# A change to a kernel

A Trainium2 kernel in raw Bass. Each change is traced through the code before it is run; then its result is given, and at the end why.

## The inputs

The reference program's inputs, by name, type and shape:

~~~text
L0_attn_x: float32 [2, 1024, 512]
L0_attn_Wq: float32 [512, 512]
L0_attn_Wk: float32 [128, 512]
L0_attn_Wv: float32 [128, 512]
L0_attn_Wo: float32 [512, 512]
L0_ffn_gate_w: float32 [512, 8]
L0_ffn_sw1: float32 [512, 704]
L0_ffn_sw2: float32 [704, 512]
L0_ffn_sw3: float32 [512, 704]
L0_ffn_rw1: float32 [8, 512, 352]
L0_ffn_rw2: float32 [8, 352, 512]
L0_ffn_rw3: float32 [8, 512, 352]
~~~

## The kernel

This version passes the check below.

~~~python
import numpy as np
import concourse.bass as bass
from concourse import mybir
P = 128
B, S, D = 2, 1024, 512
TOK = B * S
NT = TOK // P
DC = D // P
GRP = 512
NG = TOK // GRP
TPG = GRP // P
F, E, N_SHARED = 352, 8, 2
FS = F * N_SHARED
HID = FS + E * F
NCH = -(-HID // P)
SUPER = 4
NSUP = NCH // SUPER
SHARED_ONLY = FS // P
WCOL = 2 * D + D
NH, NKV = 16, 4
HD = D // NH
REP = NH // NKV
QT = S // P
SCALE = float(HD) ** -0.5
EPS = 1e-5
RSQRT_BITS = float(0x5F3759DF)
STK = 3 * HD
ROWS = STK + 2
VCOL = 2 * HD + 1
RING = 5
PBUF = 4
LAG = 4
F32 = mybir.dt.float32
F32R = mybir.dt.float32r
BF16 = mybir.dt.bfloat16
I32 = mybir.dt.int32
ALU = mybir.AluOpType
ACT = mybir.ActivationFunctionType
AX = mybir.AxisListType
def ACTIVATION(e, *args, **kw):
    return e.activation(*args, **kw)
def BN_AGGR(e, *args, **kw):
    return e.bn_aggr(*args, **kw)
def BN_STATS(e, *args, **kw):
    return e.bn_stats(*args, **kw)
def MATCH_REPLACE(e, *args, **kw):
    return e.match_replace(*args, **kw)
def MATMUL(e, *args, **kw):
    return e.matmul(*args, **kw)
def MAX(e, *args, **kw):
    return e.max(*args, **kw)
def MEMSET(e, *args, **kw):
    return e.memset(*args, **kw)
def RECIPROCAL(e, *args, **kw):
    return e.reciprocal(*args, **kw)
def SCALAR_TENSOR_TENSOR(e, *args, **kw):
    return e.scalar_tensor_tensor(*args, **kw)
def TENSOR_COPY(e, *args, **kw):
    return e.tensor_copy(*args, **kw)
def TENSOR_REDUCE(e, *args, **kw):
    return e.tensor_reduce(*args, **kw)
def TENSOR_SCALAR(e, *args, **kw):
    return e.tensor_scalar(*args, **kw)
def TENSOR_TENSOR(e, *args, **kw):
    return e.tensor_tensor(*args, **kw)
def TRANSPOSE(e, *args, **kw):
    return e.transpose(*args, **kw)
class Queue:
    def __init__(self, nc, ctx, name):
        self.sem = ctx.enter_context(nc.semaphore(f"{name}_done"))
        self.todo, self.count, self.seen = [], 0, {}
    def do(self, instruction, *args, tick=True, **kw):
        if tick:
            self.count += 1
            self.todo.append(lambda e: instruction(e, *args, **kw).then_inc(self.sem, 1))
        else:
            self.todo.append(lambda e: instruction(e, *args, **kw))
        return (self.sem, self.count) if tick else None
    def wait(self, *events):
        for event in events:
            if event is None:
                continue
            sem, value = event
            if self.seen.get(id(sem), 0) < value:
                self.seen[id(sem)] = value
                self.todo.append(lambda e, s=sem, v=value: e.wait_ge(s, v))
    def last(self):
        return (self.sem, self.count)
    def emit(self, engine):
        for step in self.todo:
            step(engine)
class Landing:
    def __init__(self, nc, ctx, name):
        self.sem, self.count = ctx.enter_context(nc.semaphore(name)), 0
    def start(self, queue, out, in_):
        self.count += 16
        queue.todo.append(lambda e: e.dma_start(out, in_).then_inc(self.sem, 16))
        return (self.sem, self.count)
def macaron(nc, ctx, x, ffn_w, gate_w, wqkv, wo, sel, rope, ident, comb, out):
    def place(name, shape, dt, at):
        at = -(-at // 32) * 32
        end = at + int(np.prod(shape[1:])) * (2 if dt == BF16 else 4)
        assert end <= nc.sbuf_usable_end, (name, end - nc.sbuf_usable_end)
        return nc.alloc_sbuf_tensor_at(name, list(shape), dt, offset=at), end
    QKV = D + 2 * NKV * HD
    x_at = -(-nc.sbuf_base // 64) * 64
    X, at = place("X", (P, NT, D), F32, x_at)
    identf, at = place("identf", (P, P), F32, at)
    identb, at = place("identb", (P, P), BF16, at)
    combS, at = place("combS", (VCOL, HD + 1), F32, at)
    mv, at = place("mv", (P, NT, 2), F32, at)
    stats, at = place("stats", (P, 2, 6), F32, at)
    rstd, at = place("rstd", (P, NT), F32, at)
    ve, at = place("ve", (P, NT), F32, at)
    nwt, at = place("nwt", (P, NT), F32, at)
    xt_at = -(-at // 32) * 32
    xTh, at = place("xTh", (P, B, DC, S), F32R, xt_at)
    xTl, at = place("xTl", (P, B, DC, S), F32R, at)
    xn_at = at
    xn, at = place("xn", (P, 2, D), F32, at)
    arena = at
    raw, at = place("raw", (P, WCOL), F32, arena)
    W, at = place("W", (P, RING, 2, WCOL), F32R, at)
    silu, at = place("silu", (P, 2, GRP), F32, at)
    hid, at = place("hid", (P, 2, GRP), F32, at)
    hidh, at = place("hidh", (P, 2, GRP), F32R, at)
    hidl, at = place("hidl", (P, 2, GRP), F32R, at)
    selS, at = place("selS", (P, NCH * P), BF16, at)
    cwT, at = place("cwT", (P, TOK), BF16, at)
    gf, at = place("gf", (P, DC, E), F32, at)
    gw, at = place("gw", (P, DC, VCOL), F32R, at)
    LT, at = place("LT", (P, GRP), F32, at)
    l16, at = place("l16", (P, NT, 2 * E), F32, at)
    r16, at = place("r16", (P, NT, 2 * E), F32, at)
    m8, at = place("m8", (P, NT, 8), F32, at)
    rmx, at = place("rmx", (P, NT), F32, at)
    rsm, at = place("rsm", (P, NT), F32, at)
    cw, at = place("cw", (P, NT, E), F32, at)
    cwb, at = place("cwb", (P, NT, P), BF16, at)
    KS, at = place("KS", (P, B, NKV, S), F32R, arena)
    V, at = place("V", (P, NT, NKV, VCOL), F32R, at)
    Wqkv, at = place("Wqkv", (P, 2, DC, QKV), F32R, at)
    qtok, at = place("qtok", (P, NT, D), F32, at)
    qtok_at = at - NT * D * 4
    OT, at = place("OT", (P, GRP), F32, at)
    wraw, _ = place("wraw", (P, DC, QKV), F32, qtok_at + (NT // 2) * D * 4)
    assert DC * QKV <= (NT // 2) * D
    qka, at = place("qka", (P, 2, NH + NKV, HD), F32, x_at)
    qkr, at = place("qkr", (P, 2, NH + NKV, HD), F32, at)
    kst, at = place("kst", (P, 2, NKV, STK), F32, at)
    ropeS, at = place("ropeS", (P, QT, 2, HD), F32, at)
    assert at <= x_at + 2 * TPG * D * 4
    Ph, at = place("Ph", (P, PBUF, 2 * GRP), F32R, x_at)
    Pl, at = place("Pl", (P, PBUF, 2 * GRP), F32R, at)
    assert at <= x_at + NT * D * 4
    TS, _ = place("TS", (P, 2, REP, STK), F32, xn_at)
    quarter = DC * S * 4
    QS = [place(f"QS{i}", (P, REP, S), F32R, xt_at + quarter * (0, 2, 1)[i])[0] for i in range(3)]
    PT, at = place("PT", (P, 3, 2 * GRP), F32, xt_at + 3 * quarter)
    nm, at = place("nm", (P, 3 * REP, 2 * QT), F32, at)
    nmf, at = place("nmf", (P, 3 * REP, QT), F32, at)
    MT, at = place("MT", (2 * QT, 2, P), F32, at)
    rL, at = place("rL", (P, 2, TPG), F32, at)
    assert at <= xn_at
    Wo, at = place("Wo", (P, 2, DC, D), F32R, arena + WCOL * 4 * (1 + 2 * (RING - 1)))
    woraw, at = place("woraw", (P, D), F32, at)
    assert at <= qtok_at
    PS = ctx.enter_context(nc.psum_tensor("PS", [P, 8, GRP], F32))
    x_home = nc.dram_tensor("x_home", (TOK, D), F32, kind="Internal").ap()
    pe, act, dve, pool, sp = (Queue(nc, ctx, n) for n in ("pe", "act", "dve", "pool", "sp"))
    in_id, in_comb, in_gate, in_sel, in_rope = (Landing(nc, ctx, n) for n in
                                                ("in_id", "in_comb", "in_gate", "in_sel", "in_rope"))
    in_raw = Landing(nc, ctx, "in_raw")
    in_wqkv = [Landing(nc, ctx, f"in_wqkv{c}") for c in range(DC)]
    in_wo = [Landing(nc, ctx, f"in_wo{c}") for c in range(3)]
    in_x = [Landing(nc, ctx, f"in_x{g}") for g in range(NG)]
    in_m = [Landing(nc, ctx, f"in_m{i}") for i in range(3 * REP)]
    out_home = [Landing(nc, ctx, f"out_home{g}") for g in range(NG)]
    out_x = [Landing(nc, ctx, f"out_x{g}") for g in range(NG)]
    bank_free = [None] * 8
    def mm3(dst, lh, ll, rh, rl, first, last):
        pe.do(MATMUL, dst, lh, rh, start=first, stop=False, tick=False)
        pe.do(MATMUL, dst, lh, rl, start=False, stop=False, tick=False)
        return pe.do(MATMUL, dst, ll, rh, start=False, stop=last, tick=last)
    def group_rows(dram, g):
        return dram[g * GRP:(g + 1) * GRP, :].rearrange("(t p) d -> p t d", p=P)
    def group_of_X(g):
        return X[:, g * TPG:(g + 1) * TPG, :]
    def tile_columns(t):
        return t // QT, slice((t % QT) * P, (t % QT + 1) * P)
    id_in = in_id.start(sp, identf[:], ident)
    X_ready = [in_x[g].start(sp, group_of_X(g), group_rows(x, g)) for g in range(NG)]
    comb_in = in_comb.start(sp, combS[:], comb)
    dve.wait(id_in)
    identb_ready = dve.do(TENSOR_COPY, identb[:], identf[:])
    def to_columns(t, src, src_ready, bank):
        b, cols = tile_columns(t)
        pe.wait(src_ready, bank_free[bank], id_in)
        for c in range(DC):
            turned = pe.do(TRANSPOSE, PS[:, bank, c * P:(c + 1) * P], src[:, c * P:(c + 1) * P], identf[:],
                           tick=(c == DC - 1))
        tile = PS[:, bank, :].rearrange("p (c n) -> p c n", c=DC)
        act.wait(turned)
        hi = act.do(ACTIVATION, xTh[:, b, :, cols], tile, ACT.Copy)
        dve.wait(turned, hi)
        lo = dve.do(TENSOR_TENSOR, xTl[:, b, :, cols], tile, xTh[:, b, :, cols], ALU.subtract)
        bank_free[bank] = lo
        return turned, lo
    xn_free = [None, None]
    def layer_norm(g, ready, banks):
        ts = slice(g * TPG, (g + 1) * TPG)
        tiles = range(g * TPG, (g + 1) * TPG)
        dve.wait(X_ready[g])
        st = [None, None]
        for t in tiles:
            if t == tiles[TPG // 2]:
                yield
            st[t % 2] = dve.do(BN_STATS, stats[:, t % 2, :], X[:, t, :])
            dve.wait(st[t % 2])
            done = dve.do(BN_AGGR, mv[:, t, :], stats[:, t % 2, :])
        dve.wait(done)
        r = dve.do(TENSOR_SCALAR, ve[:, ts], mv[:, ts, 1], EPS, None, ALU.add)
        dve.wait(r)
        r = dve.do(TENSOR_SCALAR, rstd[:, ts].bitcast(I32), ve[:, ts].bitcast(I32), -0.5, RSQRT_BITS,
                   ALU.mult, ALU.add)
        for step in range(4):
            if step == 2:
                yield
            for p, q in ((rstd, rstd), (nwt, ve)):
                dve.wait(r)
                r = dve.do(TENSOR_TENSOR, nwt[:, ts], p[:, ts], q[:, ts], ALU.mult)
            dve.wait(r)
            r = dve.do(TENSOR_SCALAR, nwt[:, ts], nwt[:, ts], -0.5, 1.5, ALU.mult, ALU.add)
            dve.wait(r)
            r = dve.do(TENSOR_TENSOR, rstd[:, ts], rstd[:, ts], nwt[:, ts], ALU.mult)
        dve.wait(r)
        waiting = None
        for t in tiles:
            dve.wait(xn_free[t % 2])
            n = dve.do(TENSOR_SCALAR, xn[:, t % 2, :], X[:, t, :], mv[:, t, 0:1], rstd[:, t:t + 1],
                       ALU.subtract, ALU.mult)
            if waiting:
                yield
                xn_free[waiting[0] % 2], _ = to_columns(*waiting, banks[waiting[0] % len(banks)])
            waiting = (t, xn[:, t % 2, :], n)
        yield
        xn_free[t % 2], ready[g] = to_columns(*waiting, banks[t % len(banks)])
    def finish(steps):
        for _ in steps:
            pass
    def ffn(x_ready, norm, arena_free, before_group, after_group):
        w_ready, w_free, raw_free = [None] * NCH, [None] * RING, [None]
        def weights(k):
            sp.wait(raw_free[0])
            got = in_raw.start(sp, raw[:], ffn_w[k])
            s = k % RING
            pool.wait(got, w_free[s])
            hi = pool.do(TENSOR_COPY, W[:, s, 0, :], raw[:])
            pool.wait(hi)
            raw_free[0] = w_ready[k] = pool.do(TENSOR_TENSOR, W[:, s, 1, :], raw[:], W[:, s, 0, :], ALU.subtract)
        for k in range(RING - 1):
            weights(k)
        yield
        sp.wait(*arena_free())
        pool.wait(*arena_free())
        got_gate = in_gate.start(sp, gf[:], gate_w)
        got_sel = in_sel.start(sp, selS[:], sel)
        weights(RING - 1)
        pool.wait(got_gate)
        z = pool.do(MEMSET, gw[:].bitcast(F32), 0.0)
        pool.wait(z)
        hi = pool.do(TENSOR_COPY, gw[:, :, 0:E], gf[:])
        pool.wait(hi)
        gate_ready = pool.do(TENSOR_TENSOR, gw[:, :, HD + 1:HD + 1 + E], gf[:], gw[:, :, 0:E], ALU.subtract)
        pad_ready = pool.do(MEMSET, l16[:], -1.0)
        z = pool.do(MEMSET, cwb[:], 0.0)
        pool.wait(z)
        ones_ready = pool.do(MEMSET, cwb[:, :, 3 * E:3 * E + 1], 1.0)
        cw_ready, lt_free = [None] * NG, [None]
        BG = 7
        def router(g):
            ts, gb, gs = slice(g * TPG, (g + 1) * TPG), g * GRP // S, slice(g * GRP % S, g * GRP % S + GRP)
            pe.wait(gate_ready, x_ready[g], bank_free[BG])
            for d in range(DC):
                for part in (xTh, xTl):
                    r = pe.do(MATMUL, PS[0:VCOL, BG, :], gw[:, d, :], part[:, gb, d, gs],
                              start=(d == 0 and part is xTh), stop=(d == DC - 1 and part is xTl))
            act.wait(r, lt_free[0])
            bank_free[BG] = r = act.do(ACTIVATION, LT[0:VCOL, :], PS[0:VCOL, BG, :], ACT.Copy)
            yield
            pe.wait(r, comb_in)
            for j in range(TPG):
                r = pe.do(MATMUL, PS[:, BG, j * E:(j + 1) * E], LT[0:VCOL, j * P:(j + 1) * P], combS[:, 0:E],
                          start=True, stop=True)
            lt_free[0] = r
            lg = PS[:, BG, 0:TPG * E].rearrange("p (t e) -> p t e", e=E)
            dve.wait(r)
            r = dve.do(TENSOR_REDUCE, rmx[:, ts], lg, AX.X, ALU.max)
            dve.wait(r, pad_ready)
            r = dve.do(TENSOR_TENSOR, l16[:, ts, 0:E], lg, rmx[:, ts].unsqueeze(2).broadcast_to([P, TPG, E]),
                       ALU.subtract)
            bank_free[BG] = r
            act.wait(r)
            r = act.do(ACTIVATION, l16[:, ts, 0:E], l16[:, ts, 0:E], ACT.Exp)
            yield
            dve.wait(r)
            r = dve.do(TENSOR_REDUCE, rsm[:, ts], l16[:, ts, 0:E], AX.X, ALU.add)
            dve.wait(r)
            dve.do(RECIPROCAL, rsm[:, ts], rsm[:, ts])
            for t in range(g * TPG, (g + 1) * TPG):
                r = dve.do(MAX, m8[:, t, :], l16[:, t, :])
            dve.wait(r)
            r = dve.do(MEMSET, m8[:, ts, 2:8], -1.0)
            dve.wait(r)
            for t in range(g * TPG, (g + 1) * TPG):
                r = dve.do(MATCH_REPLACE, r16[:, t, :], m8[:, t, :], l16[:, t, :], 0.0)
            yield
            dve.wait(r)
            r = dve.do(TENSOR_TENSOR, cw[:, ts], l16[:, ts, 0:E], r16[:, ts, 0:E], ALU.subtract)
            dve.wait(r)
            r = dve.do(TENSOR_TENSOR, cw[:, ts], cw[:, ts], rsm[:, ts].unsqueeze(2).broadcast_to([P, TPG, E]), ALU.mult)
            dve.wait(ones_ready)
            for part in range(3):
                dve.wait(r)
                dst = cwb[:, ts, part * E:(part + 1) * E]
                r = dve.do(TENSOR_COPY, dst, cw[:, ts])
                if part < 2:
                    dve.wait(r)
                    r = dve.do(TENSOR_TENSOR, cw[:, ts], cw[:, ts], dst, ALU.subtract)
            yield
            turned = PS[:, BG, 0:GRP // 2].bitcast(BF16)
            pe.wait(r, identb_ready, bank_free[BG])
            for j in range(TPG):
                r = pe.do(TRANSPOSE, turned[:, j * P:(j + 1) * P], cwb[:, g * TPG + j, :], identb[:])
            dve.wait(r)
            cw_ready[g] = bank_free[BG] = dve.do(TENSOR_COPY, cwT[:, g * GRP:(g + 1) * GRP], turned)
        silu_free, hid_free = [None] * 2, [None] * 2
        Y_free = [bank_free[j] for j in range(TPG)]
        BANK_A, BANK_B, BANK_M = 4, 5, 6
        beside = []
        def second(item):
            k, c, g, s, i, ready = item
            pe.wait(ready)
            first, last = c == 0, c == SUPER - 1
            w2h, w2l = W[:, s, 0, 2 * D:], W[:, s, 1, 2 * D:]
            for j in range(TPG):
                if first:
                    pe.wait(Y_free[j])
                dst, js = PS[:, j, :], slice(j * P, (j + 1) * P)
                pe.do(MATMUL, dst, hidh[:, i, js], w2h, start=first, stop=False, tick=False)
                pe.do(MATMUL, dst, hidh[:, i, js], w2l, start=False, stop=False, tick=False)
                done = pe.do(MATMUL, dst, hidl[:, i, js], w2h, start=False, stop=last)
                if last:
                    t = g * TPG + j
                    dve.wait(done)
                    Y_free[j] = X_ready[g] = dve.do(SCALAR_TENSOR_TENSOR, X[:, t, :], dst, 0.5, X[:, t, :],
                                                    ALU.mult, ALU.add)
            hid_free[i] = done
            if last and k == NCH - 1:
                after_group(g, beside)
            if g == NG - 1:
                w_free[s] = done
                if k + RING < NCH:
                    weights(k + RING)
        def advance():
            if beside and next(beside[0], "end") == "end":
                beside.pop(0)
        pending, step = [], 0
        for sup in range(NSUP):
            for g in range(NG):
                gb, gs = g * GRP // S, slice(g * GRP % S, g * GRP % S + GRP)
                if sup == 0 and g == 0:
                    beside += [norm(1), norm(2), router(0), norm(3)] + [router(n) for n in range(1, NG)]
                while x_ready[g] is None:
                    advance()
                for c in range(SUPER):
                    k = sup * SUPER + c
                    s, i = k % RING, step % 2
                    step += 1
                    routed = k >= SHARED_ONLY
                    while routed and cw_ready[g] is None:
                        advance()
                    pe.wait(w_ready[k], x_ready[g])
                    for bank, col in ((BANK_A, 0), (BANK_B, D)):
                        pe.wait(bank_free[bank])
                        for d in range(DC):
                            ws = slice(col + d * P, col + (d + 1) * P)
                            done = mm3(PS[:, bank, :], W[:, s, 0, ws], W[:, s, 1, ws],
                                       xTh[:, gb, d, gs], xTl[:, gb, d, gs], d == 0, d == DC - 1)
                        if bank == BANK_A:
                            a_done = done
                    b_done = done
                    advance()
                    if routed:
                        pe.wait(cw_ready[g], got_sel, bank_free[BANK_M])
                        m_done = pe.do(MATMUL, PS[:, BANK_M, :], selS[:, k * P:(k + 1) * P],
                                       cwT[:, g * GRP:(g + 1) * GRP], start=True, stop=True)
                    act.wait(a_done, silu_free[i])
                    sl = bank_free[BANK_A] = act.do(ACTIVATION, silu[:, i, :], PS[:, BANK_A, :], ACT.Silu)
                    dve.wait(sl, b_done, hid_free[i])
                    h = dve.do(TENSOR_TENSOR, hid[:, i, :], silu[:, i, :], PS[:, BANK_B, :], ALU.mult)
                    bank_free[BANK_B] = silu_free[i] = h
                    if routed:
                        dve.wait(h, m_done)
                        h = bank_free[BANK_M] = dve.do(TENSOR_TENSOR, hid[:, i, :], hid[:, i, :],
                                                       PS[:, BANK_M, :], ALU.mult)
                    dve.wait(h)
                    h = dve.do(TENSOR_COPY, hidh[:, i, :], hid[:, i, :])
                    dve.wait(h)
                    h = dve.do(TENSOR_TENSOR, hidl[:, i, :], hid[:, i, :], hidh[:, i, :], ALU.subtract)
                    pending.append((k, c, g, s, i, h))
                    if len(pending) > 1:
                        second(pending.pop(0))
                    advance()
        second(pending.pop(0))
        while beside:
            advance()
        for j in range(TPG):
            bank_free[j] = Y_free[j]
    def attention(h_ready, home):
        ends = [q.last() for q in (pe, act, dve, pool)]
        for q in (pe, act, dve, pool, sp):
            q.wait(*ends)
        w_ready = []
        got = [in_wqkv[c].start(sp, wraw[:, c, :], wqkv[:, c, :]) for c in range(DC)]
        for c in range(DC):
            act.wait(got[c])
            hi = act.do(ACTIVATION, Wqkv[:, 0, c, :], wraw[:, c, :], ACT.Copy)
            dve.wait(hi, got[c])
            w_ready.append(dve.do(TENSOR_TENSOR, Wqkv[:, 1, c, :], wraw[:, c, :], Wqkv[:, 0, c, :], ALU.subtract))
        vones = pool.do(MEMSET, V[:, :, :, HD:HD + 1].bitcast(F32), 1.0)
        pool.wait(vones)
        ones = pool.do(MEMSET, KS[STK:ROWS, :, :, :].bitcast(F32), 1.0)
        sp.wait(*home)
        got_rope = in_rope.start(sp, ropeS[:], rope)
        for q in (act, dve, pool):
            q.wait(*home)
        half = HD // 2
        NQK = NH + NKV
        kst_free, qk_free = [None, None], [None, None]
        def project(t, banks):
            b, cols = tile_columns(t)
            bq = banks[0]
            pe.wait(h_ready[t // TPG], bank_free[bq], bank_free[bq + 1])
            for part, n0, n1 in ((0, 0, D), (1, D, QKV)):
                for c in range(DC):
                    pe.wait(w_ready[c])
                    done = mm3(PS[:, bq + part, 0:n1 - n0], xTh[:, b, c, cols], xTl[:, b, c, cols],
                               Wqkv[:, 0, c, n0:n1], Wqkv[:, 1, c, n0:n1], c == 0, c == DC - 1)
            i = t % 2
            qk = PS[:, bq:bq + 2, :].rearrange("p b n -> p (b n)")[:, 0:NQK * HD].rearrange("p (h d) -> p h d", d=HD)
            v = PS[:, bq + 1, NKV * HD:2 * NKV * HD].rearrange("p (h d) -> p h d", d=HD)
            cos = ropeS[:, t % QT, 0:1, :].broadcast_to([P, NQK, HD])
            sin = ropeS[:, t % QT, 1:2, :].broadcast_to([P, NQK, HD])
            dve.wait(done, got_rope, qk_free[i])
            dve.do(TENSOR_TENSOR, qkr[:, i, :, 0:half], qk[:, :, half:], sin[:, :, 0:half], ALU.mult)
            dve.do(TENSOR_TENSOR, qkr[:, i, :, half:], qk[:, :, 0:half], sin[:, :, half:], ALU.mult)
            r = dve.do(TENSOR_TENSOR, qka[:, i, :, :], qk, cos, ALU.mult)
            act.wait(r, ones)
            return t, v, r, bq, act.do(ACTIVATION, V[:, t, :, 0:HD], v, ACT.Copy)
        def rotate(t, v, products, bq, v_hi):
            i = t % 2
            dve.wait(v_hi)
            bank_free[bq] = bank_free[bq + 1] = dve.do(TENSOR_TENSOR, V[:, t, :, HD + 1:], v, V[:, t, :, 0:HD],
                                                       ALU.subtract)
            dve.wait(products)
            k = dve.do(TENSOR_TENSOR, qka[:, i, NH:, :], qka[:, i, NH:, :], qkr[:, i, NH:, :], ALU.add)
            dve.do(TENSOR_TENSOR, qtok[:, t, :].rearrange("p (h d) -> p h d", d=HD),
                   qka[:, i, 0:NH, :], qkr[:, i, 0:NH, :], ALU.add)
            dve.wait(k, kst_free[i])
            hi = dve.do(TENSOR_COPY, kst[:, i, :, 0:HD].bitcast(F32R), qka[:, i, NH:, :])
            dve.wait(hi)
            dve.do(TENSOR_COPY, kst[:, i, :, HD:2 * HD], kst[:, i, :, 0:HD])
            qk_free[i] = dve.do(TENSOR_TENSOR, kst[:, i, :, 2 * HD:].bitcast(F32R), qka[:, i, NH:, :],
                                kst[:, i, :, 0:HD], ALU.subtract)
            return t, qk_free[i]
        def turn_keys(t, ready):
            b, cols = tile_columns(t)
            bk = 6
            pe.wait(ready, bank_free[bk])
            for h in range(NKV):
                tr = pe.do(TRANSPOSE, PS[0:STK, bk, h * P:(h + 1) * P], kst[:, t % 2, h, :], identf[:],
                           tick=(h == NKV - 1))
            kst_free[t % 2] = tr
            act.wait(tr)
            keys_ready[b] = bank_free[bk] = act.do(ACTIVATION, KS[0:STK, b, :, cols],
                                                   PS[0:STK, bk, :].rearrange("p (h n) -> p h n", n=P), ACT.Copy)
        keys_ready = [None, None]
        groups = [(b, g) for b in range(B) for g in range(NKV)]
        MISC, OB = 7, 6
        ts_free, mt_free = [None, None], [None, None]
        q_ready, m_ready = {}, {}
        pair_free, pairs, turn, stacks = {}, [], [0], [0]
        def stack_queries(n, t):
            b, g = groups[n]
            tile, i = b * QT + t, stacks[0] % 2
            stacks[0] += 1
            src = qtok[:, tile, g * REP * HD:(g + 1) * REP * HD].rearrange("p (h d) -> p h d", d=HD)
            dve.wait(ts_free[i])
            r = dve.do(TENSOR_COPY, TS[:, i, :, 0:HD].bitcast(F32R), src)
            dve.wait(r)
            dve.do(TENSOR_COPY, TS[:, i, :, 2 * HD:], TS[:, i, :, 0:HD])
            r = dve.do(TENSOR_TENSOR, TS[:, i, :, HD:2 * HD].bitcast(F32R), src, TS[:, i, :, 0:HD], ALU.subtract)
            return n, t, i, r
        def turn_queries(n, t, i, ready):
            pe.wait(ready, bank_free[MISC])
            for h in range(REP):
                tr = pe.do(TRANSPOSE, PS[0:STK, MISC, h * P:(h + 1) * P], TS[:, i, h, :], identf[:],
                           tick=(h == REP - 1))
            ts_free[i] = tr
            act.wait(tr)
            q_ready[(n, t)] = bank_free[MISC] = act.do(
                ACTIVATION, QS[n % 3][0:STK, :, t * P:(t + 1) * P],
                PS[0:STK, MISC, :].rearrange("p (h n) -> p h n", n=P), ACT.Copy)
        def take_pair():
            i = pairs[turn[0] % len(pairs)]
            turn[0] += 1
            pe.wait(pair_free.get(i))
            return i
        def row_max(n, h, t):
            b, g = groups[n]
            s = (n % 3) * REP + h
            i = take_pair()
            pe.wait(q_ready[(n, t)], keys_ready[b])
            for hf in range(2):
                done = pe.do(MATMUL, PS[:, i + hf, :], QS[n % 3][0:STK, h, t * P:(t + 1) * P],
                             KS[0:STK, b, g, hf * GRP:(hf + 1) * GRP], start=True, stop=True, tick=(hf == 1))
            dve.wait(done)
            pair_free[i] = dve.do(TENSOR_REDUCE, nmf[:, s, t:t + 1], PS[:, i:i + 2, :].rearrange("p b n -> p (b n)"),
                                  AX.X, ALU.max, negate=True)
        def split_max(n, h):
            s = (n % 3) * REP + h
            dve.wait(dve.last())
            hi = dve.do(TENSOR_COPY, nm[:, s, 0:QT].bitcast(F32R), nmf[:, s, :])
            dve.wait(hi)
            return n, h, dve.do(TENSOR_TENSOR, nm[:, s, QT:].bitcast(F32R), nmf[:, s, :], nm[:, s, 0:QT], ALU.subtract)
        def place_max(n, h, ready):
            s, j = (n % 3) * REP + h, h % 2
            pe.wait(ready, bank_free[MISC])
            tr = pe.do(TRANSPOSE, PS[0:2 * QT, MISC, 0:P], nm[:, s, :], identf[:])
            act.wait(tr, mt_free[j])
            bank_free[MISC] = r = act.do(ACTIVATION, MT[:, j, :], PS[0:2 * QT, MISC, 0:P], ACT.Copy)
            sp.wait(r)
            for part in range(2):
                m_ready[(n, h)] = mt_free[j] = in_m[s].start(
                    sp, QS[n % 3][STK + part:STK + part + 1, h, :].bitcast(F32).rearrange("p (t n) -> p t n", n=P),
                    MT[part * QT:(part + 1) * QT, j, :])
        pt_free, p_free, ot_free, rl_free = [None] * 3, [None] * PBUF, [None], [0]
        def scores(n, h, hf, pair, u):
            b, g = groups[n]
            i = take_pair()
            pe.wait(m_ready[(n, h)])
            for j in range(2):
                kt = 2 * pair + j
                done = pe.do(MATMUL, PS[:, i + j, :], KS[0:ROWS, b, g, kt * P:(kt + 1) * P],
                             QS[n % 3][0:ROWS, h, hf * GRP:(hf + 1) * GRP], start=True, stop=True, tick=(j == 1))
            act.wait(done, pt_free[u % 3])
            pair_free[i] = act.do(ACTIVATION, PT[:, u % 3, :], PS[:, i:i + 2, :].rearrange("p b n -> p (b n)"),
                                  ACT.Exp, scale=SCALE)
            return dict(n=n, h=h, hf=hf, pair=pair, u=u, ready=pair_free[i])
        def split_hi(w):
            u = w["u"]
            q, op, extra = (dve, TENSOR_COPY, ()) if hi_on_vector(w) else (act, ACTIVATION, (ACT.Copy,))
            q.wait(w["ready"], p_free[u % PBUF])
            w["ready"] = q.do(op, Ph[:, u % PBUF, :], PT[:, u % 3, :], *extra)
        def split_lo(w):
            u = w["u"]
            q = dve if lo_on_vector(w) else pool
            q.wait(w["ready"], p_free[u % PBUF])
            w["ready"] = pt_free[u % 3] = q.do(TENSOR_TENSOR, Pl[:, u % PBUF, :], PT[:, u % 3, :],
                                               Ph[:, u % PBUF, :], ALU.subtract)
        def hi_on_vector(w):
            return w["u"] % 4 == 1 or w["n"] == len(groups) - 1 and w["u"] % 4 == 3
        def lo_on_vector(w):
            return w["u"] % 4 == 2 or w["n"] == len(groups) - 1 and w["u"] % 4 != 0
        def values(w):
            n, h, hf, pair, u = (w[k] for k in ("n", "h", "hf", "pair", "u"))
            b, g = groups[n]
            pe.wait(w["ready"])
            if pair == 0:
                pe.wait(bank_free[OB])
            for j in range(2):
                kt = 2 * pair + j
                for k, part in enumerate((Ph, Pl)):
                    done = pe.do(MATMUL, PS[0:VCOL, OB, :], V[:, b * QT + kt, g, :],
                                 part[:, u % PBUF, j * GRP:(j + 1) * GRP],
                                 start=(kt == 0 and k == 0), stop=(kt == QT - 1 and k == 1), tick=(k == 1))
            p_free[u % PBUF] = done
            if pair == QT // 2 - 1:
                act.wait(done, ot_free[0])
                bank_free[OB] = r = act.do(ACTIVATION, OT[0:VCOL, :], PS[0:VCOL, OB, :], ACT.Copy)
                outputs.append((n, h, hf, r))
        def store_head(n, h, hf, r):
            b, g = groups[n]
            pe.wait(r, bank_free[MISC], comb_in)
            C = HD + 1
            for j in range(TPG):
                tr = pe.do(MATMUL, PS[:, MISC, j * C:(j + 1) * C], OT[0:VCOL, j * P:(j + 1) * P], combS[:],
                           start=True, stop=True, tick=(j == TPG - 1))
            ot_free[0] = tr
            o = PS[:, MISC, 0:TPG * C].rearrange("p (j w) -> p j w", w=C)
            q = rl_free[0] % 2
            rl_free[0] += 1
            dve.wait(tr)
            r = dve.do(RECIPROCAL, rL[:, q, :], o[:, :, HD])
            dve.wait(r)
            t0, c0 = b * QT + hf * TPG, (g * REP + h) * HD
            bank_free[MISC] = dve.do(TENSOR_TENSOR, qtok[:, t0:t0 + TPG, c0:c0 + HD], o[:, :, 0:HD],
                                     rL[:, q, :].unsqueeze(2).broadcast_to([P, TPG, HD]), ALU.mult)
        projected, rotated, stacked = [], [], []
        for t in range(NT + 2):
            if t < NT:
                projected.append(project(t, ((t % 2) * 2,) if t < QT else (0,)))
            while projected and (len(projected) > 1 or t >= QT):
                rotated.append(rotate(*projected.pop(0)))
                if len(rotated) > 1:
                    turn_keys(*rotated.pop(0))
            while rotated and t >= NT:
                turn_keys(*rotated.pop(0))
            if t == QT:
                while rotated:
                    turn_keys(*rotated.pop(0))
                pairs[:] = [2, 4]
                for i in pairs:
                    pair_free[i] = bank_free[i]
                pe.wait(bank_free[2], bank_free[3], bank_free[4], bank_free[5])
            if QT <= t < NT:
                for n in range(2):
                    stacked.append(stack_queries(n, t - QT))
                    if len(stacked) > 1:
                        turn_queries(*stacked.pop(0))
                if t == NT - 1:
                    turn_queries(*stacked.pop(0))
                for tq in ([t - QT - 1] if t > QT else []) + ([QT - 1] if t == NT - 1 else []):
                    for h in range(REP):
                        row_max(0, h, tq)
        for h in range(REP):
            place_max(*split_max(0, h))
        pairs[:] = [0, 2, 4]
        pair_free[0] = bank_free[0]
        pe.wait(bank_free[0], bank_free[1])
        work, outputs, maxima = [], [], []
        u = 0
        for n in range(len(groups)):
            for un in range(2 * REP * (QT // 2)):
                h, hf, pair = un // QT, un // (QT // 2) % 2, un % (QT // 2)
                if work:
                    split_hi(work[-1])
                    if not lo_on_vector(work[-1]):
                        split_lo(work[-1])
                work.append(scores(n, h, hf, pair, u))
                if n + 1 < len(groups):
                    row_max(n + 1, un // QT, un % QT)
                if maxima:
                    place_max(*maxima.pop(0))
                if n + 1 < len(groups) and un % QT == QT - 1:
                    maxima.append(split_max(n + 1, un // QT))
                if len(work) > 1 and lo_on_vector(work[-2]):
                    split_lo(work[-2])
                if work[0]["u"] == u - LAG:
                    values(work.pop(0))
                if outputs and pair == 0:
                    store_head(*outputs.pop(0))
                if stacked:
                    turn_queries(*stacked.pop(0))
                if n + 2 < len(groups) and un % 4 == 2:
                    stacked.append(stack_queries(n + 2, un // 4))
                u += 1
            if maxima:
                place_max(*maxima.pop(0))
        split_hi(work[-1])
        for w in work[-2:]:
            if lo_on_vector(w) or w is work[-1]:
                split_lo(w)
        store_head(*outputs.pop(0))
        for w in work:
            values(w)
        store_head(*outputs.pop(0))
        for i in (0, 2, 4):
            bank_free[i] = bank_free[i + 1] = pair_free[i]
    def project_out(loaded):
        w_ready, use = [], {}
        for c in range(DC):
            i = c % 3
            sp.wait(use.get(i))
            got = in_wo[i].start(sp, raw[:, i * D:(i + 1) * D], wo[:, c, :])
            act.wait(got)
            hi = act.do(ACTIVATION, Wo[:, 0, c, :], raw[:, i * D:(i + 1) * D], ACT.Copy)
            dve.wait(hi, got)
            use[i] = dve.do(TENSOR_TENSOR, Wo[:, 1, c, :], raw[:, i * D:(i + 1) * D], Wo[:, 0, c, :], ALU.subtract)
            w_ready.append(use[i])
        sp.wait(*w_ready)
        heads_ready = dve.last()
        turned = []
        for t in range(NT + 2):
            if t < NT:
                turned.append((t, to_columns(t, qtok[:, t, :], heads_ready, 4 + t % 4)[1]))
            if len(turned) > 2 or t >= NT:
                tt, ready = turned.pop(0)
                b, cols = tile_columns(tt)
                bk, g = tt % 4, tt // TPG
                pe.wait(ready, bank_free[bk])
                for c in range(DC):
                    pe.wait(w_ready[c])
                    done = mm3(PS[:, bk, :], xTh[:, b, c, cols], xTl[:, b, c, cols], Wo[:, 0, c, :], Wo[:, 1, c, :],
                               c == 0, c == DC - 1)
                dve.wait(done, loaded[g])
                bank_free[bk] = X_ready[g] = dve.do(TENSOR_TENSOR, X[:, tt, :], PS[:, bk, :], X[:, tt, :], ALU.add)
                if tt % TPG == TPG - 1:
                    yield g
    x1_ready, h_ready, x3_ready = [None] * NG, [None] * NG, [None] * NG
    home = [None] * NG
    def to_attention(g, beside):
        sp.wait(X_ready[g])
        home[g] = out_home[g].start(sp, group_rows(x_home, g), group_of_X(g))
        beside.append(layer_norm(g, h_ready, [7]))
    steps = ffn_steps = ffn(x1_ready, lambda g: layer_norm(g, x1_ready, [7]), lambda: (), None, to_attention)
    next(ffn_steps)
    finish(layer_norm(0, x1_ready, [4, 5, 6, 7]))
    finish(ffn_steps)
    attention(h_ready, home)
    loop_done = [q.last() for q in (pe, act, dve, pool)]
    for q in (act, pool, sp, dve, pe):
        q.wait(*loop_done)
    loaded = [in_x[g].start(sp, group_of_X(g), group_rows(x_home, g)) for g in range(NG)]
    projecting = project_out(loaded)
    second_ffn = ffn(x3_ready, lambda g: layer_norm(g, x3_ready, [7]), lambda: (pe.last(),), None,
                     lambda g, beside: (sp.wait(X_ready[g]),
                                        out_x[g].start(sp, group_rows(out, g), group_of_X(g))))
    g = next(projecting)
    next(second_ffn)
    for g in projecting:
        if g == NG - 1:
            finish(layer_norm(0, x3_ready, [4, 5, 6, 7]))
    finish(second_ffn)
    for o in out_x:
        sp.wait((o.sem, o.count))
    block = ctx.enter_context(nc.Block())
    @block.sync
    def _(e):
        sp.emit(e)
    @block.tensor
    def _(e):
        pe.emit(e)
    @block.scalar
    def _(e):
        act.emit(e)
    @block.vector
    def _(e):
        dve.emit(e)
    @block.gpsimd
    def _(e):
        pool.emit(e)
def shape_constants():
    ident = np.eye(P, dtype=np.float32)
    sel = np.zeros((P, NCH * P), np.float32)
    for e in range(E):
        for part in range(3):
            sel[part * E + e, FS + e * F:FS + (e + 1) * F] = 1.0
    sel[3 * E, :FS] = 1.0
    inv = (1.0 / np.float32(10000.0) ** (np.arange(0, HD, 2, dtype=np.float32) / np.float32(HD))).astype(np.float32)
    ang = np.arange(S, dtype=np.float32)[:, None] * inv[None, :]
    cos = np.cos(ang).astype(np.float32)
    sin = np.sin(ang).astype(np.float32)
    rope = np.stack([np.concatenate([cos, cos], 1), np.concatenate([-sin, sin], 1)], 1)
    rope = np.ascontiguousarray(rope.reshape(QT, P, 2, HD).transpose(1, 0, 2, 3))
    comb = np.zeros((VCOL, HD + 1), np.float32)
    comb[:HD + 1] = np.eye(HD + 1)
    comb[HD + 1:, :HD] = np.eye(HD)
    return ident, sel, rope, comb
def kernel(**inputs):
    from contextlib import ExitStack
    import ml_dtypes
    import concourse.bacc as bacc
    from concourse.bass_utils import run_bass_kernel_spmd
    a = {k: np.asarray(v) for k, v in inputs.items()}
    w1 = np.concatenate([a["L0_ffn_sw1"], a["L0_ffn_rw1"].transpose(1, 0, 2).reshape(D, E * F)], axis=1)
    w3 = np.concatenate([a["L0_ffn_sw3"], a["L0_ffn_rw3"].transpose(1, 0, 2).reshape(D, E * F)], axis=1)
    w2 = np.concatenate([a["L0_ffn_sw2"], a["L0_ffn_rw2"].reshape(E * F, D)], axis=0)
    pad = NCH * P - HID
    def columns(w):
        w = np.pad(w, ((0, 0), (0, pad)))
        return w.reshape(DC, P, NCH, P).transpose(2, 1, 0, 3).reshape(NCH, P, D)
    ffn_w = np.concatenate([columns(w1), columns(w3), np.pad(w2, ((0, pad), (0, 0))).reshape(NCH, P, D)], axis=2)
    def rows(w):
        return w.reshape(DC, P, -1).transpose(1, 0, 2)
    ident, sel, rope, comb = shape_constants()
    arrays = {
        "x": a["L0_attn_x"].reshape(TOK, D),
        "ffn_w": ffn_w,
        "gate_w": rows(a["L0_ffn_gate_w"]),
        "wqkv": rows(np.concatenate([a["L0_attn_Wq"], a["L0_attn_Wk"], a["L0_attn_Wv"]], axis=0).T),
        "wo": rows(a["L0_attn_Wo"].T),
        "sel": sel.astype(ml_dtypes.bfloat16),
        "rope": rope,
        "ident": ident,
        "comb": comb,
    }
    arrays = {k: np.ascontiguousarray(v) for k, v in arrays.items()}
    nc = bacc.Bacc("TRN2", target_bir_lowering=False, num_devices=1)
    args = {k: nc.dram_tensor(k, v.shape, mybir.dt.from_np(v.dtype), kind="ExternalInput").ap()
            for k, v in arrays.items()}
    out = nc.dram_tensor("y", (TOK, D), F32, kind="ExternalOutput").ap()
    with ExitStack() as ctx:
        macaron(nc, ctx, out=out, **args)
    got = run_bass_kernel_spmd(nc, [arrays], core_ids=[0])
    return got.results[0]["y"].reshape(B, S, D)
~~~

## The check

Each version is built for the chip and then run in the instruction-level simulator with its race detector on. The run must end, and the outputs must be finite and agree with the reference within bounds. A version can fail by a data race, a semaphore race, a deadlock, NaN or inf, wrong values, a read of memory that it has not written, or a refusal by the build. The simulator fills memory that was never written with NaN and refuses most reads of bytes that still belong to an earlier tile.

## Change 1, to the kernel above

~~~diff
--- before.py
+++ after.py
@@ -153,12 +153,13 @@
     Ph, at = place("Ph", (P, PBUF, 2 * GRP), F32R, x_at)
     Pl, at = place("Pl", (P, PBUF, 2 * GRP), F32R, at)
     assert at <= x_at + NT * D * 4
-    TS, _ = place("TS", (P, 2, REP, STK), F32, xn_at)
+    TS, at = place("TS", (P, 2, REP, STK), F32, xn_at)
+    nmf, at = place("nmf", (P, 3 * REP, QT), F32, at)
+    assert at <= arena
     quarter = DC * S * 4
     QS = [place(f"QS{i}", (P, REP, S), F32R, xt_at + quarter * (0, 2, 1)[i])[0] for i in range(3)]
     PT, at = place("PT", (P, 3, 2 * GRP), F32, xt_at + 3 * quarter)
     nm, at = place("nm", (P, 3 * REP, 2 * QT), F32, at)
-    nmf, at = place("nmf", (P, 3 * REP, QT), F32, at)
     MT, at = place("MT", (2 * QT, 2, P), F32, at)
     rL, at = place("rL", (P, 2, TPG), F32, at)
     assert at <= xn_at
@@ -438,12 +439,14 @@
         half = HD // 2
         NQK = NH + NKV
         kst_free, qk_free = [None, None], [None, None]
-        def project(t, banks):
+        k_hi, k_dup, queries = {}, {}, {}
+        def project(t, bq):
             b, cols = tile_columns(t)
-            bq = banks[0]
             pe.wait(h_ready[t // TPG], bank_free[bq], bank_free[bq + 1])
             for part, n0, n1 in ((0, 0, D), (1, D, QKV)):
                 for c in range(DC):
+                    if c == DC // 2 or part and c == 0:
+                        yield
                     pe.wait(w_ready[c])
                     done = mm3(PS[:, bq + part, 0:n1 - n0], xTh[:, b, c, cols], xTl[:, b, c, cols],
                                Wqkv[:, 0, c, n0:n1], Wqkv[:, 1, c, n0:n1], c == 0, c == DC - 1)
@@ -452,32 +455,33 @@
             v = PS[:, bq + 1, NKV * HD:2 * NKV * HD].rearrange("p (h d) -> p h d", d=HD)
             cos = ropeS[:, t % QT, 0:1, :].broadcast_to([P, NQK, HD])
             sin = ropeS[:, t % QT, 1:2, :].broadcast_to([P, NQK, HD])
+            act.wait(done, ones)
+            v_hi = act.do(ACTIVATION, V[:, t, :, 0:HD], v, ACT.Copy)
             dve.wait(done, got_rope, qk_free[i])
             dve.do(TENSOR_TENSOR, qkr[:, i, :, 0:half], qk[:, :, half:], sin[:, :, 0:half], ALU.mult)
             dve.do(TENSOR_TENSOR, qkr[:, i, :, half:], qk[:, :, 0:half], sin[:, :, half:], ALU.mult)
-            r = dve.do(TENSOR_TENSOR, qka[:, i, :, :], qk, cos, ALU.mult)
-            act.wait(r, ones)
-            return t, v, r, bq, act.do(ACTIVATION, V[:, t, :, 0:HD], v, ACT.Copy)
-        def rotate(t, v, products, bq, v_hi):
-            i = t % 2
+            products = dve.do(TENSOR_TENSOR, qka[:, i, :, :], qk, cos, ALU.mult)
             dve.wait(v_hi)
             bank_free[bq] = bank_free[bq + 1] = dve.do(TENSOR_TENSOR, V[:, t, :, HD + 1:], v, V[:, t, :, 0:HD],
                                                        ALU.subtract)
             dve.wait(products)
             k = dve.do(TENSOR_TENSOR, qka[:, i, NH:, :], qka[:, i, NH:, :], qkr[:, i, NH:, :], ALU.add)
-            dve.do(TENSOR_TENSOR, qtok[:, t, :].rearrange("p (h d) -> p h d", d=HD),
-                   qka[:, i, 0:NH, :], qkr[:, i, 0:NH, :], ALU.add)
-            dve.wait(k, kst_free[i])
-            hi = dve.do(TENSOR_COPY, kst[:, i, :, 0:HD].bitcast(F32R), qka[:, i, NH:, :])
-            dve.wait(hi)
-            dve.do(TENSOR_COPY, kst[:, i, :, HD:2 * HD], kst[:, i, :, 0:HD])
-            qk_free[i] = dve.do(TENSOR_TENSOR, kst[:, i, :, 2 * HD:].bitcast(F32R), qka[:, i, NH:, :],
-                                kst[:, i, :, 0:HD], ALU.subtract)
-            return t, qk_free[i]
+            act.wait(k, kst_free[i])
+            k_hi[t] = act.do(ACTIVATION, kst[:, i, :, 0:HD].bitcast(F32R), qka[:, i, NH:, :], ACT.Copy)
+            pool.wait(products)
+            queries[t] = qk_free[i] = pool.do(TENSOR_TENSOR, qtok[:, t, :].rearrange("p (h d) -> p h d", d=HD),
+                                              qka[:, i, 0:NH, :], qkr[:, i, 0:NH, :], ALU.add)
+            pool.wait(k_hi[t])
+            k_dup[t] = pool.do(TENSOR_COPY, kst[:, i, :, HD:2 * HD], kst[:, i, :, 0:HD])
+        def split_keys(t):
+            i = t % 2
+            dve.wait(k_hi[t])
+            return t, dve.do(TENSOR_TENSOR, kst[:, i, :, 2 * HD:].bitcast(F32R), qka[:, i, NH:, :],
+                             kst[:, i, :, 0:HD], ALU.subtract)
         def turn_keys(t, ready):
             b, cols = tile_columns(t)
             bk = 6
-            pe.wait(ready, bank_free[bk])
+            pe.wait(ready, k_dup[t], bank_free[bk])
             for h in range(NKV):
                 tr = pe.do(TRANSPOSE, PS[0:STK, bk, h * P:(h + 1) * P], kst[:, t % 2, h, :], identf[:],
                            tick=(h == NKV - 1))
@@ -496,14 +500,16 @@
             tile, i = b * QT + t, stacks[0] % 2
             stacks[0] += 1
             src = qtok[:, tile, g * REP * HD:(g + 1) * REP * HD].rearrange("p (h d) -> p h d", d=HD)
-            dve.wait(ts_free[i])
-            r = dve.do(TENSOR_COPY, TS[:, i, :, 0:HD].bitcast(F32R), src)
-            dve.wait(r)
-            dve.do(TENSOR_COPY, TS[:, i, :, 2 * HD:], TS[:, i, :, 0:HD])
+            (hi, op, extra), copy = ((act, ACTIVATION, (ACT.Copy,)), pool) if n < 2 else ((dve, TENSOR_COPY, ()), dve)
+            hi.wait(queries[tile], ts_free[i])
+            r = hi.do(op, TS[:, i, :, 0:HD].bitcast(F32R), src, *extra)
+            copy.wait(r)
+            dup = copy.do(TENSOR_COPY, TS[:, i, :, 2 * HD:], TS[:, i, :, 0:HD])
+            dve.wait(r)
             r = dve.do(TENSOR_TENSOR, TS[:, i, :, HD:2 * HD].bitcast(F32R), src, TS[:, i, :, 0:HD], ALU.subtract)
-            return n, t, i, r
-        def turn_queries(n, t, i, ready):
-            pe.wait(ready, bank_free[MISC])
+            return n, t, i, dup, r
+        def turn_queries(n, t, i, *ready):
+            pe.wait(*ready, bank_free[MISC])
             for h in range(REP):
                 tr = pe.do(TRANSPOSE, PS[0:STK, MISC, h * P:(h + 1) * P], TS[:, i, h, :], identf[:],
                            tick=(h == REP - 1))
@@ -607,38 +613,34 @@
             t0, c0 = b * QT + hf * TPG, (g * REP + h) * HD
             bank_free[MISC] = dve.do(TENSOR_TENSOR, qtok[:, t0:t0 + TPG, c0:c0 + HD], o[:, :, 0:HD],
                                      rL[:, q, :].unsqueeze(2).broadcast_to([P, TPG, HD]), ALU.mult)
-        projected, rotated, stacked = [], [], []
-        for t in range(NT + 2):
-            if t < NT:
-                projected.append(project(t, ((t % 2) * 2,) if t < QT else (0,)))
-            while projected and (len(projected) > 1 or t >= QT):
-                rotated.append(rotate(*projected.pop(0)))
-                if len(rotated) > 1:
-                    turn_keys(*rotated.pop(0))
-            while rotated and t >= NT:
-                turn_keys(*rotated.pop(0))
-            if t == QT:
-                while rotated:
-                    turn_keys(*rotated.pop(0))
-                pairs[:] = [2, 4]
-                for i in pairs:
-                    pair_free[i] = bank_free[i]
-                pe.wait(bank_free[2], bank_free[3], bank_free[4], bank_free[5])
-            if QT <= t < NT:
-                for n in range(2):
-                    stacked.append(stack_queries(n, t - QT))
-                    if len(stacked) > 1:
-                        turn_queries(*stacked.pop(0))
-                if t == NT - 1:
-                    turn_queries(*stacked.pop(0))
-                for tq in ([t - QT - 1] if t > QT else []) + ([QT - 1] if t == NT - 1 else []):
-                    for h in range(REP):
-                        row_max(0, h, tq)
+        stacked = []
+        for t in range(NT):
+            tq = t - QT
+            if tq == 0:
+                pairs[:] = [4]
+                pe.wait(bank_free[4], bank_free[5])
+            if tq >= 0:
+                turn_queries(*stacked.pop(0))
+            steps = project(t, (t % 2) * 2)
+            next(steps)
+            if t > 0:
+                turn_keys(*keys)
+            if tq >= 0:
+                turn_queries(*stacked.pop(0))
+            for h in range(REP - 1):
+                if tq >= 0:
+                    row_max(0, h, tq)
+                next(steps, None)
+            if tq >= 0:
+                row_max(0, REP - 1, tq)
+            keys = split_keys(t)
+            if 0 <= tq + 1 < QT:
+                stacked += [stack_queries(n, tq + 1) for n in range(2)]
+        turn_keys(*keys)
         for h in range(REP):
             place_max(*split_max(0, h))
         pairs[:] = [0, 2, 4]
-        pair_free[0] = bank_free[0]
-        pe.wait(bank_free[0], bank_free[1])
+        pe.wait(*bank_free[0:4])
         work, outputs, maxima = [], [], []
         u = 0
         for n in range(len(groups)):
~~~

### Trace

1. Inventory of the diff.
 - Placement: `TS` now advances `at`; `nmf` moves from the `xTl` quarter to behind `TS` in the `xn` bytes.
 - `project`: a generator with base bank `bq`, three kinds of new split points, and `v_hi` issued by ACT before the DVE products. `rotate` is folded in.
 - `k_hi` moves to ACT; the query add and `k_dup` move to Pool; `split_keys` is new on DVE.
 - `turn_keys` also waits `k_dup[t]`.
 - `stack_queries`: ACT and Pool for n < 2; `turn_queries` takes two events.
 - Main loop: projection alternates banks 0/1 and 2/3 throughout, row maxima use pair 4 only, and the hand-over to three pairs changes.

2. Space. HD=32, REP=4, STK=96. `TS` is 2·4·96·4 = 3072 bytes and `nmf` is 3·4·8·4 = 384, together 3456. The region `xn` is 2·512·4 = 4096, so `assert at <= arena` holds. `PT` sets `at` afresh afterwards. Earlier users of `xn` are behind `q.wait(*ends)`, and the next layer norm is behind `loop_done`.

3. Why `nmf` moves: its old place lay in the quarter of `xTl` for batch 1, which `project` still reads for t = 8..15. Row maxima now run between project segments, and the new place is not in that quarter. `nm` and `MT` remain there, but are first written by `split_max(0, h)` after t=15, when DVE has already passed `dve.wait(done, ...)` for project(15). Those bytes are safe.

4. Generator count. With DC=4 the condition is `c == 2 or (part and c == 0)`: yields at part 0 c=2, part 1 c=0, part 1 c=2, three in all. Per trip there is one `next(steps)` plus `REP - 1` = 3 calls of `next(steps, None)`. The fourth call runs to the end and sets `k_hi[t]`, so `split_keys(t)` finds it on trips 0, 7 and 15 alike.

5. Queue of stacks. End of t=7 stacks (0,0),(1,0); t=8 pops both, in order, before `row_max(0, 0, 0)`, so `q_ready[(0,0)]` exists. End of t=14 stacks tile 7; t=15 pops both and stacks none. `queries[0..7]` exist by then. `keys_ready[0]` at t=8 comes from `turn_keys(7)`, called after the first segment and before the maxima.

6. Can a deadlock form? Each wait takes an event that an earlier `do` or `start` has returned, so program order is a valid execution order for all queues. No cycle.

7. Reuse of `qka[i]` and `qkr[i]` at t against t-2: `dve.wait(... qk_free[i])` covers the Pool add. ACT's read for `k_hi[t-2]` is covered because `split_keys(t-2)` executed `dve.wait(k_hi[t])` for that tile on the same DVE queue. The other readers are DVE's own earlier instructions: the key add, known complete through `k_hi`, and the residual of `split_keys(t-2)`, known complete through PE's wait for `ready` in `turn_keys(t-2)` and then `done`.

8. `kst[i]`: ACT waits `kst_free[i]`, set by `turn_keys(t-2)` during trip t-1. DVE and Pool write their thirds after waiting `k_hi[t]`, hence also after that transpose. PE waits `ready` and `k_dup[t]`, covering all three thirds.

9. `qtok` for tiles 8..15 overlays `wraw`. Pool waits `products`, a DVE event later than all the weight subtractions, and these waited ACT's copies. Stacking waits `queries[tile]`; Pool's `dup` waits `r`, DVE's residual waits `r`, and PE waits both. `ts_free[i]` is waited by the high part, which precedes the other two writes.

10. `Ph`/`Pl` overlay `qka`, `qkr` and `kst`. The final `turn_keys(*keys)` makes PE wait `k_dup[15]`, later on Pool than `queries[15]`; the scores follow on PE and ACT waits for them. All old readers are finished.

11. Banks. Batch 1 uses 0..3 for projection, 4/5 for maxima, 6 for keys, 7 for queries. `pe.wait(*bank_free[0:4])` replaces the missing `pair_free` entries for 0 and 2, and pair 4 carries its own. `QS[0]` and `QS[1]` overwrite batch 0 quarters only after PE transposes that follow project(7).

12. Now who reads banks bq and bq+1 after `done`. `qk` covers NQK·HD = 640 columns: all 512 of bq and columns 0..127 of bq+1. `v` is columns 128..255 of bq+1. Trip t=0: `done` on bank 1 releases both `act.wait(done, ones)` and, once the rope has landed, `dve.wait(done, got_rope, qk_free[i])`. ACT then reads bank 1 for `V[:, 0, :, 0:HD]`, while DVE reads heads 16..19 of `qk` in bank 1 in three products.

13. Does anything order these? DVE's `dve.wait(v_hi)` stands after the third product, so it protects only the low-part subtraction. ACT no longer has a wait on the products. The removed lines were `r = dve.do(... qka ...)` and `act.wait(r, ones)`; as V's copy reads nothing that `r` produced, that wait served to keep ACT off the bank until DVE had left it. Other bookkeeping cannot restore it: `qk_free[i]` concerns Pool, and `ones` concerns the memset.

14. Is a pair of reads harmless, with disjoint columns? The Trainium skill's page "PSUM — Partial Sum Buffer" says no: ScalarE and VectorE on one bank and quadrant at the same time collide, reads against reads included, disjoint columns too, and readers may get wrong data. Both accesses span all 128 partitions. By t=2 (banks 2/3 at t=1, 0/1 at t=2) the rope is long in place, `qk_free` is an older Pool event, and both engines are mainly released by the same matmul. The overlap recurs over sixteen tiles.

15. Weighing. Buffers, event counts, yields and operand rules close; Pool touches only SBUF. The remaining fault is the unordered ACT and DVE access to bank bq+1 in `project`, met at the first tiles of attention. Values would probably agree in a simulator that models no corruption, so the forecast failure is the conflict report. The uncertainty is whether the detector counts two reads; the dropped `act.wait(r, ones)` suggests that it matters.

Verdict before the run: it fails with a data race (chance of passing: 24 in 100).

### Result

The version failed with a data race.

~~~text
PsumBankConflict: PSUM bank conflict (core 0): DVE READ(PS) and the earlier Activation READ(PS) both use PSUM bank 1, partitions 0-31, and nothing orders them: the earlier instruction is Activation instruction #157 and engine DVE is only synchronized with Activation instructions through #156.
Prior Instruction I-14772 : ACT Activation wait:S[pool_done]>=64 out=[dt.float32r@V_80_set:[[4160, 128], [65, 4], [1, 32]]] in=[dt.float32@PS_set+640:[[4096, 128], [1, 128]], 0, 1, 0] func=ActivationFunctionType.Copy  update:S[act_done]++1
Current Instruction I-18863 : DVE TensorTensor wait:S[in_rope]>=16 out=[dt.float32@qkr_86_set:[[1280, 128], [32, 20], [1, 16]]] in=[dt.float32@PS_set+16:[[4096, 128], [32, 20], [1, 16]], dt.float32@ropeS_88_set+32:[[512, 128], [0, 20], [1, 16]]] op=AluOpType.mult  update:S[dve_done]++1
~~~

## Trying a fix

Steps 12 and 13 found this fault: Activation #157 is the V copy at `PS_set+640`, bank 1. The DVE product into `qkr_86_set` starts at `PS_set+16` and runs into that bank, knowing Activation only through #156. A repair must order both; waiting `v_hi` before the products keeps the change's order.

~~~diff
--- before.py
+++ after.py
@@ -458,5 +458,5 @@
             act.wait(done, ones)
             v_hi = act.do(ACTIVATION, V[:, t, :, 0:HD], v, ACT.Copy)
-            dve.wait(done, got_rope, qk_free[i])
+            dve.wait(done, got_rope, qk_free[i], v_hi)
             dve.do(TENSOR_TENSOR, qkr[:, i, :, 0:half], qk[:, :, half:], sin[:, :, 0:half], ALU.mult)
             dve.do(TENSOR_TENSOR, qkr[:, i, :, half:], qk[:, :, 0:half], sin[:, :, half:], ALU.mult)
~~~

All three products and the low-part subtraction now follow the ACT read, and PE reuses the pair only after that subtraction. `v_hi` needs only `done` and the older `ones`, so no cycle forms. The later `dve.wait(v_hi)` adds nothing and no count changes. Banks 4 to 7 keep their own free events. The remaining risk is a hidden fault among the interleaved ACT, Pool and DVE writes of `kst` and `TS`, whose bytes are disjoint. Chance of passing: 89 in 100.

The patched version passed the check.

The pass confirms that the race is gone and that no second fault stood behind it in this check; the patched version was not run on a chip. The patch cures the fault. All three products read bank bq+1, so each needs the order. It gives up the overlap of the V copy with the products, their reads of bank bq included, but keeps ACT first and every moved operation. Making ACT wait for the last product, as before the change, would also order the two engines on the bank, but it would take back the early V copy.

## Why change 1 failed

The rule comes from the message and the Trainium skill's page "PSUM — Partial Sum Buffer": ScalarE and VectorE reads of one bank and quadrant at once collide, even at disjoint columns. Before the change, ACT waited for the last product. On a chip the error is raised, and reads mostly return wrong data, when the two reads overlap in time (not run).

The trace in hindsight. The forecast was right. Steps 12 to 14 decided it.

Step 9 is false in its range: "`qtok` for tiles 8..15 overlays `wraw`". `wraw` takes 4·768·4 = 12288 bytes and a `qtok` tile 512·4 = 2048, so it covers six tiles, 8..13. The ordering argument there is unaffected.

Step 3 says that `split_max(0, h)` first writes `nm` and `MT`. It writes only `nm`; ACT writes `MT` in `place_max`, after a PE transpose that waits for `split_max`, so the conclusion holds.

Step 10 says that `Ph` and `Pl` overlay `qka`, `qkr` and `kst`. Those three take 5120 + 5120 + 3072 = 13312 bytes from `x_at`, and `Ph` alone takes 16384, so only `Ph` overlays them; the argument is unaffected.

Step 14's "The overlap recurs over sixteen tiles" is an estimate of timing; the message shows one pair.

The result settles step 15's doubt: the detector does count two reads. The patched version keeps the placements, the three yields and the Pool work of the change.

To carry over. When a change moves one engine's access to PSUM relative to another engine's, or removes a wait between them, map each operand to its banks and check that the two engines are still ordered on every shared bank and quadrant, even when both only read, and even at disjoint columns. A removed wait on an unrelated result may have been that order.
